# A change to a kernel

A Trainium2 kernel in raw Bass. Each change is traced through the code before it is run; then its result is given, and at the end why.

## The inputs

From the reference program:

~~~python
kernel_name = 'mk_xattn_ffn_d1_seqx_r2_6088c4'
~~~

The reference program's inputs, by name, type and shape:

~~~text
x: float32 [2, 2048, 512]
ctx_1024: float32 [2, 128, 512]
mask_Bx1xSxS2_fk0: float32 [2, 1, 2048, 128]
L0_xattn_wq_w: float32 [512, 512]
L0_xattn_wq_b: float32 [512]
L0_xattn_wk_w: float32 [512, 512]
L0_xattn_wk_b: float32 [512]
L0_xattn_wv_w: float32 [512, 512]
L0_xattn_wv_b: float32 [512]
L0_xattn_wo_w: float32 [512, 512]
L0_xattn_wo_b: float32 [512]
L0_ffn_w_freq_real: float32 [512, 512]
L0_ffn_w_freq_imag: float32 [512, 512]
L0_ffn_bias: float32 [512]
~~~

## The kernel

This version passes the check below.

~~~python
from contextlib import ExitStack
import concourse.bass as bass
from concourse import mybir
ALU = mybir.AluOpType
ACT = mybir.ActivationFunctionType
AX = mybir.AxisListType
F32 = mybir.dt.float32
F32R = mybir.dt.float32r
F16 = mybir.dt.float16
D = 512
NB = 2
S = 2048
KEYS = 128
CH = 256
NC = NB * S // CH
NS = 4 * NC
V0, V1 = -12, NS + 14
NEG = 1e9
MASK_SCALE = 1e-9 / 32.0 ** 0.5
EPS = 1e-5
NX = 6
NM = 3
NZ = 3
NO = 6
def plan():
    fills, slots = [], {}
    early = {
        -10: [("CT", 0), ("CT", 1)],
        -9: [("K", 0)],
        -8: [("K", 1)],
        -7: [("V", 0), ("V", 1)],
        -3: [("U", 0)], -2: [("U", 1)], -1: [("U", 2)], 0: [("U", 3)],
        3: [("M", 0)], 4: [("M", 1)], 5: [("M", 2)], 6: [("M", 3)],
    }
    for v in range(V0, V1):
        c, r = divmod(v, 4)
        g = {
            0: [("Q", c + 1, 0), ("WO", c - 2, 1)],
            1: [("Q", c + 1, 1), ("T2", c - 2, 0), ("FF", c - 3, 1)],
            2: [("XT", c + 2, 0), ("T2", c - 2, 1), ("FF", c - 2, 0)],
            3: [("XT", c + 2, 1), ("WO", c - 1, 0)],
        }[r]
        g = [f for f in g if 0 <= f[1] < NC] + early.get(v, [])
        base = len(fills)
        fills += g
        gs = [("G", base + i) for i in range(len(g))]
        items = [("S", v, 0), ("S", v, 1)] if 0 <= v < NS else []
        items += gs[:1]
        if 0 <= v - 2 < NS:
            items += [("PT", v - 2, 0), ("PT", v - 2, 1)]
        items += gs[1:2]
        if 0 <= v - 3 < NS:
            items += [("PV", v - 3)]
        items += gs[2:]
        slots[v] = (items, [base + i for i in range(len(g))])
    return fills, slots
def build(nc, x, ctx_in, mask, wq, bq, wk, bk, wv, bv, wo, bo, lparts, tables, bf, eye, out):
    fills, slots = plan()
    at = {f: n for n, f in enumerate(fills)}
    with ExitStack() as stack:
        def sem(name):
            return stack.enter_context(nc.semaphore(name))
        base = 16512
        top = nc.sbuf_usable_end
        stack.enter_context(nc.sbuf_tensor("arena", [128, (top - base) // 4 - 16], F32))
        pos = [base]
        def sb(name, shape, dt, where=None):
            n = 2 if dt == F16 else 4
            for s in shape[1:]:
                n *= s
            n = (n + 31) // 32 * 32
            a = pos[0] if where is None else where
            if where is None:
                pos[0] += n
            assert a + n <= top, (name, a + n, top)
            return nc.alloc_sbuf_tensor_at(name, shape, dt, offset=a), a
        xs, _ = sb("xs", [128, NX, 2, D], F32)
        xn, _ = sb("xn", [128, 2, D], F32)
        xth, _ = sb("xth", [128, 4, CH], F32R)
        xtl, _ = sb("xtl", [128, 4, CH], F32R)
        wqh, _ = sb("wqh", [128, 4, D], F32R)
        wql, _ = sb("wql", [128, 4, D], F32R)
        woh, _ = sb("woh", [128, 4, D], F32R)
        wol, _ = sb("wol", [128, 4, D], F32R)
        mh, _ = sb("mh", [128, 4, D], F32R)
        ml, _ = sb("ml", [128, 4, D], F32R)
        qh, _ = sb("qh", [128, 4, CH], F16)
        ql, _ = sb("ql", [128, 4, CH], F16)
        qs0, _ = sb("qs0", [128, 4, 4, CH], F16)
        qs1, a_qs1 = sb("qs1", [128, 4, 4, CH], F16)
        qs = [qs0, qs1]
        ks, _ = sb("ks", [128, 4, 4, NB, KEYS], F16)
        vs, _ = sb("vs", [128, NB, D], F32)
        ones, _ = sb("ones", [128, 128], F32)
        ident, _ = sb("ident", [128, 128], F32)
        ms, _ = sb("ms", [128, NM, 2, KEYS], F32)
        zs, a_zs = sb("zs", [128, NZ, 2, 4, KEYS], F32)
        pt, a_pt = sb("pt", [128, 2, 4, CH], F32)
        rec, _ = sb("rec", [128, 2, CH], F32)
        cn, _ = sb("cn", [128, 2, CH], F32)
        ch, a_ch = sb("ch", [128, 2, 4, CH], F32R)
        cl, _ = sb("cl", [128, 2, 4, CH], F32R)
        x1, _ = sb("x1", [128, NO, D], F32)
        x1n, _ = sb("x1n", [128, 2, D], F32)
        x1h, a_x1h = sb("x1h", [128, 2, 4, 128], F32R)
        x1l, _ = sb("x1l", [128, 2, 4, 128], F32R)
        bob, _ = sb("bob", [128, D], F32)
        bfb, _ = sb("bfb", [128, D], F32)
        bqc, _ = sb("bqc", [128, 4], F32)
        bkc, _ = sb("bkc", [128, 4], F32)
        bvr, _ = sb("bvr", [1, D], F32)
        half, _ = sb("half", [128, 2], F32)
        st1, _ = sb("st1", [128, 2, 6], F32)
        ag1, _ = sb("ag1", [128, 2, 2, 2], F32)
        sm1, _ = sb("sm1", [128, 2, 3, 2], F32)
        st2, _ = sb("st2", [128, 2, 6], F32)
        ag2, _ = sb("ag2", [128, 2, 2], F32)
        sm2, _ = sb("sm2", [128, 2, 4], F32)
        nmin, _ = sb("nmin", [128, 4, 8], F32)
        nbias, _ = sb("nbias", [128, 4, 8], F32)
        us, a_us = sb("us", [128, 4, D], F32)
        wvs, a_wv = sb("wvs", [128, 4, D], F32)
        wks, _ = sb("wks", [128, 4, D], F32, a_zs)
        cxs, _ = sb("cxs", [128, NB, D], F32, a_zs + 8192)
        cxt, _ = sb("cxt", [128, NB, 4, KEYS], F32, a_pt)
        kh, _ = sb("kh", [128, 4, NB, KEYS], F16, a_qs1)
        kl, _ = sb("kl", [128, 4, NB, KEYS], F16, a_qs1 + 2048)
        lp, _ = sb("lp", [128, 16, 512], F32, a_ch)
        tb, _ = sb("tb", [128, 4, D], F32, a_x1h)
        wqs, _ = sb("wqs", [128, 4, D], F32, a_us)
        wos, _ = sb("wos", [128, 4, D], F32, a_wv)
        bank = [stack.enter_context(nc.psum_tensor(f"bank{i}", [128, 512], F32)) for i in range(8)]
        A, PB, CX, G = bank[0:3], bank[3:5], bank[5], bank[6:8]
        d_x = [sem(f"d_x{i}") for i in range(NX)]
        d_m = [sem(f"d_m{i}") for i in range(NM)]
        d_q = [sem(f"d_q{i}") for i in range(2)]
        d_o = [sem(f"d_o{i}") for i in range(NO)]
        d_eye, d_cx, d_wq, d_wk, d_wv, d_wo = (sem(f"d_{n}") for n in ("eye", "cx", "wq", "wk", "wv", "wo"))
        d_b, d_lp, d_tb, d_ks = (sem(f"d_{n}") for n in ("b", "lp", "tb", "ks"))
        g_done, sc_done, pt_done, pv_done = (sem(n) for n in ("g_done", "sc_done", "pt_done", "pv_done"))
        g_hi, ex_done, pt_copied, ch_done = (sem(n) for n in ("g_hi", "ex_done", "pt_copied", "ch_done"))
        w_hi = sem("w_hi")
        g_free, tt_done, eq_done, mn_done = (sem(n) for n in ("g_free", "tt_done", "eq_done", "mn_done"))
        rc_done, cn_done, s1_done, a1_done, s2_done, a2_done, w_lo = (
            sem(n) for n in ("rc_done", "cn_done", "s1_done", "a1_done", "s2_done", "a2_done", "w_lo"))
        p_const, p_ms, p_nb, p_cl, p_n1, p_xb, p_n2, p_x1b, p_sm, p_l = (
            sem(n) for n in ("p_const", "p_ms", "p_nb", "p_cl", "p_n1", "p_xb", "p_n2", "p_x1b", "p_sm", "p_l"))
        hi_count = {}
        for n, f in enumerate(fills):
            if f[0] in ("XT", "Q", "T2", "M", "K"):
                hi_count[n] = len(hi_count) + 1
        def tile_of(c, t):
            return 2 * c + t
        x_d = x.rearrange("b (c t p) d -> p (b c) t d", t=2, p=128)
        m_d = mask.rearrange("b o (c t p) k -> p (b o c) t k", t=2, p=128)
        o_d = out.rearrange("b (n p) d -> p (b n) d", p=128)
        def w_view(w):
            return w.rearrange("(k p) n -> p k n", p=128)
        block = stack.enter_context(nc.Block())
        @block.sync
        def _(sp):
            def load_x(c):
                if c >= NX:
                    sp.wait_ge(g_free, at["WO", c - NX, 1] + 1)
                sp.dma_start(xs[:, c % NX], x_d[:, c]).then_inc(d_x[c % NX], 16)
            def load_mask(c):
                if c >= NM:
                    sp.wait_ge(tt_done, 2 * (4 * (c - NM) + 3) + 2)
                sp.dma_start(ms[:, c % NM], m_d[:, c]).then_inc(d_m[c % NM], 16)
            def stack_q(c):
                sp.wait_ge(g_free, at["Q", c, 1] + 1)
                if c == 1:
                    sp.wait_ge(d_ks, 12 * 16)
                if c >= 2:
                    sp.wait_ge(sc_done, 2 * (4 * (c - 2) + 3) + 2)
                for j in range(4):
                    for k, src in enumerate((qh, ql, qh)):
                        sp.dma_start(qs[c % 2][32 * k:32 * k + 32, :, j, :],
                                     src[32 * j:32 * j + 32, :, :]).then_inc(d_q[c % 2], 16)
            def store(c, t):
                n = tile_of(c, t)
                sp.wait_ge(g_free, at["FF", c, t] + 1)
                sp.dma_start(o_d[:, n], x1[:, n % NO, :]).then_inc(d_o[n % NO], 16)
            load_x(0)
            sp.dma_start(ident[:], eye).then_inc(d_eye, 16)
            sp.dma_start(cxs[:], ctx_in.rearrange("b k d -> k b d")).then_inc(d_cx, 16)
            sp.dma_start(wks[:], w_view(wk)).then_inc(d_wk, 16)
            sp.dma_start(wqs[:], w_view(wq)).then_inc(d_wq, 16)
            sp.dma_start(bqc[:], bq).then_inc(d_b, 16)
            sp.dma_start(bkc[:], bk).then_inc(d_b, 16)
            sp.dma_start(bvr[:], bv.rearrange("(o n) -> o n", o=1)).then_inc(d_b, 16)
            sp.dma_start(bob[:], bo.rearrange("(o n) -> o n", o=1).broadcast_to([128, D])).then_inc(d_b, 16)
            sp.dma_start(bfb[:], bf.rearrange("(o n) -> o n", o=1).broadcast_to([128, D])).then_inc(d_b, 16)
            sp.dma_start(wvs[:], w_view(wv)).then_inc(d_wv, 16)
            load_x(1)
            load_mask(0)
            for i in range(4):
                sp.dma_start(lp[:, 4 * i:4 * i + 4, :], lparts[:, 4 * i:4 * i + 4, :]).then_inc(d_lp, 16)
            sp.dma_start(tb[:], tables).then_inc(d_tb, 16)
            load_x(2)
            sp.wait_ge(g_free, at["K", 1] + 1)
            for j in range(4):
                for k, src in enumerate((kh, kh, kl)):
                    sp.dma_start(ks[32 * k:32 * k + 32, :, j, :, :].rearrange("p g b k -> p g (b k)"),
                                 src[32 * j:32 * j + 32].rearrange("p g b k -> p g (b k)")).then_inc(d_ks, 16)
            sp.wait_ge(g_done, at["V", 1] + 1)
            sp.dma_start(wos[:], w_view(wo)).then_inc(d_wo, 16)
            for v in range(V0, V1):
                c, r = divmod(v, 4)
                if r == 2 and 0 <= c + 1 < NC:
                    stack_q(c + 1)
                if r == 0 and 3 <= c + 3 < NC:
                    load_x(c + 3)
                if r == 0 and 1 <= c + 1 < NC:
                    load_mask(c + 1)
                if r == 3 and 0 <= c - 2 < NC:
                    store(c - 2, 0)
                if r == 2 and 0 <= c - 3 < NC:
                    store(c - 3, 1)
            for i in range(NO):
                sp.wait_ge(d_o[i], 16 * len(range(i, 2 * NC, NO)))
        @block.tensor
        def _(pe):
            def split_mm(o, pairs):
                mm = []
                for (h, l), (m, n) in pairs:
                    mm += [(h, m), (h, n), (l, m)]
                for i, (a, b) in enumerate(mm):
                    last = pe.matmul(o, a, b, start=(i == 0), stop=(i == len(mm) - 1))
                return last
            def full_mm(o, pairs):
                for i, (a, b) in enumerate(pairs):
                    last = pe.matmul(o, a, b, start=(i == 0), stop=(i == len(pairs) - 1))
                return last
            def fill(n):
                kind, c, *rest = fills[n]
                f = rest[0] if rest else 0
                o = G[n % 2]
                if n >= 2:
                    pe.wait_ge(g_free, n - 1)
                if kind == "CT":
                    if c == 0:
                        pe.wait_ge(d_eye, 16)
                        pe.wait_ge(d_cx, 16)
                    for k in range(4):
                        last = pe.transpose(o[:, 128 * k:128 * k + 128], cxs[:, c, 128 * k:128 * k + 128], ident[:])
                elif kind == "K":
                    pe.wait_ge(d_wk, 16)
                    pe.wait_ge(g_free, at["CT", 1] + 1)
                    for i in range(2):
                        g = 2 * c + i
                        last = full_mm(o[:, 256 * i:256 * i + 256],
                                       [(wks[:, k, 128 * g:128 * g + 128], cxt[:, :, k, :]) for k in range(4)])
                elif kind == "V":
                    pe.wait_ge(d_wv, 16)
                    pe.wait_ge(d_b, 5 * 16)
                    pe.wait_ge(p_const, 1)
                    last = full_mm(o[:], [(cxt[:, c, k, :], wvs[:, k, :]) for k in range(4)]
                                   + [(ones[0:1, :], bvr[:])])
                elif kind == "U":
                    pe.wait_ge(p_l, 12)
                    pe.wait_ge(d_tb, 16)
                    u, dt = divmod(c, 2)
                    pairs = []
                    for part in range(2):
                        for k in range(2):
                            lhs = lp[:, 4 * (2 * u + part), 256 * k + 128 * dt:256 * k + 128 * dt + 128]
                            pairs.append((lhs, tb[:, 2 * part + k, :]))
                    last = full_mm(o[:], pairs)
                elif kind == "M":
                    pe.wait_ge(g_free, at["U", 3] + 1)
                    last = full_mm(o[:], [(us[:, k, 128 * c:128 * c + 128], tb[:, k, :]) for k in range(4)])
                elif kind == "XT":
                    pe.wait_ge(p_n1, 2 * c + 2)
                    for i in range(2):
                        for t in range(2):
                            a = 256 * i + 128 * t
                            k = 2 * f + i
                            last = pe.transpose(o[:, a:a + 128], xn[:, t, 128 * k:128 * k + 128], ident[:])
                elif kind == "Q":
                    pe.wait_ge(w_lo, 1)
                    pe.wait_ge(g_free, at["XT", c, 1] + 1)
                    for i in range(2):
                        g = slice(128 * (2 * f + i), 128 * (2 * f + i) + 128)
                        last = split_mm(o[:, 256 * i:256 * i + 256],
                                        [((wqh[:, k, g], wql[:, k, g]), (xth[:, k, :], xtl[:, k, :]))
                                         for k in range(4)])
                elif kind == "WO":
                    pe.wait_ge(w_lo, 2)
                    pe.wait_ge(ch_done, 4 * c + 4)
                    pe.wait_ge(p_cl, 4 * c + 4)
                    g = slice(128 * f, 128 * f + 128)
                    last = split_mm(o[:], [((ch[:, c % 2, k, g], cl[:, c % 2, k, g]), (woh[:, k, :], wol[:, k, :]))
                                           for k in range(4)])
                elif kind == "T2":
                    pe.wait_ge(p_n2, tile_of(c, f) + 1)
                    for k in range(4):
                        last = pe.transpose(o[:, 128 * k:128 * k + 128], x1n[:, f, 128 * k:128 * k + 128], ident[:])
                elif kind == "FF":
                    pe.wait_ge(g_free, max(at["T2", c, f], at["M", 3]) + 1)
                    last = split_mm(o[:], [((x1h[:, f, k, :], x1l[:, f, k, :]), (mh[:, k, :], ml[:, k, :]))
                                           for k in range(4)])
                last.then_inc(g_done, 1)
            def scores(s, t):
                n = 2 * s + t
                c, g = divmod(s, 4)
                if s == 0:
                    pe.wait_ge(d_ks, 12 * 16)
                if g == 0:
                    pe.wait_ge(d_q[c % 2], 12 * 16 * (c // 2 + 1))
                if n >= 3:
                    pe.wait_ge(tt_done, n - 2)
                for j in range(4):
                    last = pe.matmul(A[n % 3][:, 128 * j:128 * j + 128], qs[c % 2][0:96, g, j, 128 * t:128 * t + 128],
                                     ks[0:96, g, j, c // (NC // NB), :], start=True, stop=True)
                last.then_inc(sc_done, 1)
            def turn(s, f):
                n = 2 * s + f
                pe.wait_ge(ex_done, s + 1)
                if n >= 2:
                    pe.wait_ge(pt_copied, n - 1)
                for i in range(2):
                    for t in range(2):
                        a = 256 * i + 128 * t
                        last = pe.transpose(PB[f][:, a:a + 128], zs[:, s % NZ, t, 2 * f + i, :], ident[:])
                last.then_inc(pt_done, 1)
            def weigh(s):
                c, g = divmod(s, 4)
                b = c // (NC // NB)
                pe.wait_ge(pt_copied, 2 * s + 2)
                if s >= 1:
                    pe.wait_ge(cn_done, s)
                else:
                    pe.wait_ge(g_free, at["V", 1] + 1)
                for half_, lhs in enumerate((None, ones)):
                    for j in range(4):
                        h = 32 * (4 * g + j)
                        w = vs[:, b, h:h + 32] if lhs is None else ones[:, 0:32]
                        last = pe.matmul(CX[32 * j:32 * j + 32, 256 * half_:256 * half_ + 256], w,
                                         pt[:, s % 2, j, :], start=True, stop=True)
                last.then_inc(pv_done, 1)
            for v in range(V0, V1):
                for item in slots[v][0]:
                    if item[0] == "S":
                        scores(*item[1:])
                    elif item[0] == "G":
                        fill(item[1])
                    elif item[0] == "PT":
                        turn(*item[1:])
                    else:
                        weigh(item[1])
        @block.scalar
        def _(act):
            def hi(n):
                if n not in hi_count:
                    return
                kind, c, *rest = fills[n]
                f = rest[0] if rest else 0
                src = G[n % 2]
                act.wait_ge(g_done, n + 1)
                if kind == "XT":
                    last = act.copy(xth[:, 2 * f:2 * f + 2, :], src[:])
                elif kind == "T2":
                    last = act.copy(x1h[:, f, :, :], src[:])
                elif kind == "M":
                    last = act.copy(mh[:, c, :], src[:])
                elif kind == "K":
                    if c == 0:
                        act.wait_ge(d_b, 5 * 16)
                    for i in range(2):
                        g = 2 * c + i
                        last = act.activation(kh[:, g], src[:, 256 * i:256 * i + 256].rearrange(
                            "p (b k) -> p b k", b=NB), ACT.Identity, bias=bkc[:, g:g + 1])
                elif kind == "Q":
                    if f == 0 and c >= 1:
                        act.wait_ge(d_q[(c - 1) % 2], 12 * 16 * ((c - 1) // 2 + 1))
                    for i in range(2):
                        g = 2 * f + i
                        last = act.activation(qh[:, g, :], src[:, 256 * i:256 * i + 256], ACT.Identity,
                                              bias=bqc[:, g:g + 1])
                last.then_inc(g_hi, 1)
            def exps(s, t):
                if t == 0:
                    act.wait_ge(p_nb, s + 1)
                for j in range(4):
                    z = zs[:, s % NZ, t, j, :]
                    last = act.activation(z, z, ACT.Exp, bias=nbias[:, s % 4, 4 * t + j:4 * t + j + 1], scale=-NEG)
                if t == 1:
                    last.then_inc(ex_done, 1)
            def copy_pt(s, f):
                act.wait_ge(pt_done, 2 * s + f + 1)
                if f == 0 and s >= 2:
                    act.wait_ge(pv_done, s - 1)
                act.copy(pt[:, s % 2, 2 * f:2 * f + 2, :], PB[f][:]).then_inc(pt_copied, 1)
            def ctx_hi(s):
                c, g = divmod(s, 4)
                act.wait_ge(cn_done, s + 1)
                if g == 0 and c >= 2:
                    act.wait_ge(g_done, at["WO", c - 2, 1] + 1)
                act.copy(ch[:, c % 2, g, :], cn[:, s % 2, :]).then_inc(ch_done, 1)
            for v in range(V0, V1):
                g = slots[v][1]
                if v == -9:
                    act.wait_ge(d_wq, 16)
                    act.copy(wqh[:], wqs[:]).then_inc(w_hi, 1)
                if v == 1:
                    act.wait_ge(d_wo, 16)
                    act.copy(woh[:], wos[:]).then_inc(w_hi, 1)
                if 0 <= v - 2 < NS:
                    copy_pt(v - 2, 0)
                for n in g[:1]:
                    hi(n)
                if 0 <= v - 2 < NS:
                    copy_pt(v - 2, 1)
                if 0 <= v - 1 < NS:
                    exps(v - 1, 0)
                for n in g[1:2]:
                    hi(n)
                if 0 <= v - 3 < NS:
                    ctx_hi(v - 3)
                if 0 <= v - 1 < NS:
                    exps(v - 1, 1)
                for n in g[2:]:
                    hi(n)
        @block.vector
        def _(dve):
            def lo(n):
                kind, c, *rest = fills[n]
                f = rest[0] if rest else 0
                src = G[n % 2]
                if n in hi_count:
                    dve.wait_ge(g_hi, hi_count[n])
                else:
                    dve.wait_ge(g_done, n + 1)
                if kind == "CT":
                    last = dve.tensor_copy(cxt[:, c], src[:].rearrange("p (k n) -> p k n", k=4))
                elif kind == "V":
                    last = dve.tensor_copy(vs[:, c, :], src[:])
                elif kind == "U":
                    last = dve.tensor_scalar(us[:, c, :], src[:], 1.0 / D, None, ALU.mult)
                elif kind == "M":
                    last = dve.tensor_tensor(ml[:, c, :], src[:], mh[:, c, :].bitcast(F32), ALU.subtract)
                elif kind == "XT":
                    last = dve.tensor_tensor(xtl[:, 2 * f:2 * f + 2, :],
                                             src[:].rearrange("p (k n) -> p k n", k=2),
                                             xth[:, 2 * f:2 * f + 2, :].bitcast(F32), ALU.subtract)
                elif kind == "T2":
                    last = dve.tensor_tensor(x1l[:, f, :, :], src[:].rearrange("p (k n) -> p k n", k=4),
                                             x1h[:, f, :, :].bitcast(F32), ALU.subtract)
                elif kind == "K":
                    for i in range(2):
                        g = 2 * c + i
                        last = dve.scalar_tensor_tensor(
                            out=kl[:, g], in0=src[:, 256 * i:256 * i + 256].rearrange("p (b k) -> p b k", b=NB),
                            scalar=bkc[:, g:g + 1], in1=kh[:, g], op0=ALU.add, op1=ALU.subtract)
                elif kind == "Q":
                    for i in range(2):
                        g = 2 * f + i
                        last = dve.scalar_tensor_tensor(
                            out=ql[:, g, :], in0=src[:, 256 * i:256 * i + 256], scalar=bqc[:, g:g + 1],
                            in1=qh[:, g, :], op0=ALU.add, op1=ALU.subtract)
                elif kind == "WO":
                    n1 = tile_of(c, f)
                    dve.wait_ge(p_xb, n1 + 1)
                    if n1 >= NO:
                        dve.wait_ge(d_o[n1 % NO], 16 * (n1 // NO))
                    last = dve.tensor_tensor(x1[:, n1 % NO, :], src[:], xs[:, c % NX, f, :], ALU.add)
                elif kind == "FF":
                    n1 = tile_of(c, f)
                    dve.wait_ge(p_x1b, n1 + 1)
                    last = dve.tensor_tensor(x1[:, n1 % NO, :], src[:], x1[:, n1 % NO, :], ALU.add)
                last.then_inc(g_free, 1)
            def mask_mul(s, t):
                n = 2 * s + t
                c = s // 4
                dve.wait_ge(sc_done, n + 1)
                dve.wait_ge(p_ms, c + 1)
                if t == 0 and s >= NZ:
                    dve.wait_ge(pt_done, 2 * (s - NZ) + 2)
                dve.tensor_tensor(zs[:, s % NZ, t], A[n % 3][:].rearrange("p (h k) -> p h k", h=4),
                                  ms[:, c % NM, t, :].unsqueeze(1).broadcast_to([128, 4, KEYS]),
                                  ALU.mult).then_inc(tt_done, 1)
            def zero_to_neg(s):
                z = zs[:, s % NZ].rearrange("p t h k -> p (t h k)")
                dve.wait_ge(tt_done, 2 * s + 2)
                dve.scalar_tensor_tensor(out=z, in0=z, scalar=0.0, in1=z, op0=ALU.is_equal,
                                         op1=ALU.subtract).then_inc(eq_done, 1)
            def least(s):
                dve.wait_ge(eq_done, s + 1)
                dve.tensor_reduce(nmin[:, s % 4, :], zs[:, s % NZ].rearrange("p t h k -> p (t h) k"),
                                  AX.X, ALU.min).then_inc(mn_done, 1)
            def ctx_norm(s):
                dve.wait_ge(pv_done, s + 1)
                dve.reciprocal(rec[:, s % 2, :], CX[:, 256:512]).then_inc(rc_done, 1)
                if s >= 2:
                    dve.wait_ge(ch_done, s - 1)
                    dve.wait_ge(p_cl, s - 1)
                dve.wait_ge(rc_done, s + 1)
                dve.tensor_tensor(cn[:, s % 2, :], CX[:, 0:256], rec[:, s % 2, :], ALU.mult).then_inc(cn_done, 1)
            def stats1(c, t):
                n = tile_of(c, t)
                if t == 0:
                    dve.wait_ge(d_x[c % NX], 16 * (c // NX + 1))
                    if c >= 2:
                        dve.wait_ge(p_n1, 2 * (c - 2) + 2)
                dve.bn_stats(st1[:, t, :], xs[:, c % NX, t, :]).then_inc(s1_done, 1)
                dve.wait_ge(s1_done, n + 1)
                dve.bn_aggr(ag1[:, c % 2, t, :], st1[:, t, :]).then_inc(a1_done, 1)
            def stats2(c, t):
                n = tile_of(c, t)
                dve.wait_ge(g_free, at["WO", c, t] + 1)
                if n >= 2:
                    dve.wait_ge(p_n2, n - 1)
                dve.bn_stats(st2[:, t, :], x1[:, n % NO, :]).then_inc(s2_done, 1)
                dve.wait_ge(s2_done, n + 1)
                dve.bn_aggr(ag2[:, t, :], st2[:, t, :]).then_inc(a2_done, 1)
            for v in range(V0, V1):
                c, r = divmod(v, 4)
                g = slots[v][1]
                if v == -9:
                    dve.wait_ge(w_hi, 1)
                    dve.tensor_tensor(wql[:], wqs[:], wqh[:].bitcast(F32), ALU.subtract).then_inc(w_lo, 1)
                if v == 1:
                    dve.wait_ge(w_hi, 2)
                    dve.tensor_tensor(wol[:], wos[:], woh[:].bitcast(F32), ALU.subtract).then_inc(w_lo, 1)
                if 0 <= v < NS:
                    mask_mul(v, 0)
                    mask_mul(v, 1)
                for n in g[:1]:
                    lo(n)
                if 0 <= v < NS:
                    zero_to_neg(v)
                for n in g[1:2]:
                    lo(n)
                if 0 <= v < NS:
                    least(v)
                if 0 <= v - 3 < NS:
                    ctx_norm(v - 3)
                for n in g[2:]:
                    lo(n)
                if r == 3 and 0 <= c + 3 < NC:
                    stats1(c + 3, 0)
                if r == 0 and 0 <= c + 2 < NC:
                    stats1(c + 2, 1)
                if r == 3 and 0 <= c - 1 < NC:
                    stats2(c - 1, 0)
                if r == 0 and 0 <= c - 2 < NC:
                    stats2(c - 2, 1)
        @block.gpsimd
        def _(pool):
            small = [0]
            def step(ins):
                small[0] += 1
                ins.then_inc(p_sm, 1)
                pool.wait_ge(p_sm, small[0])
            def norm1(c):
                pool.wait_ge(a1_done, 2 * c + 2)
                a, m = ag1[:, c % 2], sm1[:, c % 2]
                step(pool.tensor_scalar(m[:, 0, :], a[:, :, 1], EPS, None, ALU.add))
                step(pool.tensor_tensor(m[:, 1, :], m[:, 0, :], half[:], ALU.pow))
                step(pool.tensor_scalar(m[:, 2, :], a[:, :, 0], -1.0, None, ALU.mult))
                if c >= 1:
                    pool.wait_ge(g_done, at["XT", c - 1, 1] + 1)
                for t in range(2):
                    pool.tensor_scalar(xn[:, t, :], xs[:, c % NX, t, :], m[:, 2, t:t + 1], m[:, 1, t:t + 1],
                                       ALU.add, ALU.mult).then_inc(p_n1, 1)
            def add_bo(c, t):
                if c == 0 and t == 0:
                    pool.wait_ge(d_b, 5 * 16)
                pool.wait_ge(p_n1, 2 * c + t + 1)
                z = xs[:, c % NX, t, :]
                pool.tensor_tensor(z, z, bob[:], ALU.add).then_inc(p_xb, 1)
            def norm2(c, t):
                n = tile_of(c, t)
                pool.wait_ge(a2_done, n + 1)
                m = sm2[:, t]
                step(pool.tensor_scalar(m[:, 0:1], ag2[:, t, 1:2], EPS, None, ALU.add))
                step(pool.tensor_tensor(m[:, 1:2], m[:, 0:1], half[:, 0:1], ALU.pow))
                step(pool.tensor_scalar(m[:, 2:3], ag2[:, t, 0:1], -1.0, None, ALU.mult))
                if n >= 2:
                    pool.wait_ge(g_done, at["T2", c - 1, t] + 1)
                z = x1[:, n % NO, :]
                pool.tensor_scalar(x1n[:, t, :], z, m[:, 2:3], m[:, 1:2], ALU.add, ALU.mult).then_inc(p_n2, 1)
                pool.wait_ge(p_n2, n + 1)
                pool.tensor_tensor(z, z, bfb[:], ALU.add).then_inc(p_x1b, 1)
            def scale_mask(c):
                pool.wait_ge(d_m[c % NM], 16 * (c // NM + 1))
                z = ms[:, c % NM]
                pool.tensor_scalar(z, z, MASK_SCALE, None, ALU.mult).then_inc(p_ms, 1)
            def bias(s):
                pool.wait_ge(mn_done, s + 1)
                if s >= 4:
                    pool.wait_ge(ex_done, s - 3)
                pool.tensor_scalar(nbias[:, s % 4, :], nmin[:, s % 4, :], NEG, None, ALU.mult).then_inc(p_nb, 1)
            def ctx_lo(s):
                c, g = divmod(s, 4)
                pool.wait_ge(ch_done, s + 1)
                pool.tensor_tensor(cl[:, c % 2, g, :], cn[:, s % 2, :], ch[:, c % 2, g, :].bitcast(F32),
                                   ALU.subtract).then_inc(p_cl, 1)
            def fold():
                n = [0]
                def op(i, j, o):
                    n[0] += 1
                    pool.tensor_tensor(lp[:, i, :], lp[:, i, :], lp[:, j, :], o).then_inc(p_l, 1)
                    pool.wait_ge(p_l, n[0])
                pool.wait_ge(d_lp, 4 * 16)
                for q, (o1, o2) in enumerate(((ALU.add, ALU.add), (ALU.subtract, ALU.add),
                                              (ALU.add, ALU.subtract), (ALU.subtract, ALU.subtract))):
                    op(4 * q, 4 * q + 1, o1)
                    op(4 * q + 2, 4 * q + 3, o1)
                    op(4 * q, 4 * q + 2, o2)
            pool.memset(ones[:], 1.0).then_inc(p_const, 1)
            pool.memset(half[:], -0.5).then_inc(p_const, 1)
            pool.wait_ge(p_const, 2)
            for v in range(V0, V1):
                c, r = divmod(v, 4)
                if v == -7:
                    fold()
                if 0 <= v - 3 < NS:
                    ctx_lo(v - 3)
                if r == 0 and 0 <= c - 2 < NC:
                    norm2(c - 2, 0)
                if r == 1 and 0 <= c - 2 < NC:
                    norm2(c - 2, 1)
                if r == 0 and 0 <= c + 2 < NC:
                    norm1(c + 2)
                if r == 2 and 0 <= c + 1 < NC:
                    scale_mask(c + 1)
                if 0 <= v < NS:
                    bias(v)
                if r == 1 and 0 <= c + 2 < NC:
                    add_bo(c + 2, 0)
                if r == 2 and 0 <= c + 2 < NC:
                    add_bo(c + 2, 1)
def host_layout(wr, wi):
    import numpy as np
    n = D // 2
    k = np.arange(n)
    p, q = k, (D - k) % D
    z = np.zeros((n, n), wr.dtype)
    def four(m):
        return [m[np.ix_(p, p)].copy(), m[np.ix_(q, p)].copy(), m[np.ix_(p, q)].copy(), m[np.ix_(q, q)].copy()]
    l1 = four(wr)
    a, b, c, d = four(wi)
    a[0], b[0], c[0], d[0] = wr[n, p], z[0], wr[n, q], z[0]
    l2 = [a, b, c, d]
    c, d, a, b = four(wi)
    a[:, 0], b[:, 0], c[:, 0], d[:, 0] = wr[p, n], wr[q, n], z[0], z[0]
    l3 = [a, b, c, d]
    a, b, c, d = four(wr)
    a[0], b[0], c[0], d[0] = wi[n, q], wi[n, p], z[0], z[0]
    a[:, 0], b[:, 0], c[:, 0], d[:, 0] = wi[p, n], wi[q, n], z[0], z[0]
    a[0, 0], b[0, 0] = wr[n, n], z[0, 0]
    l4 = [a, b, c, d]
    parts = np.stack([m.reshape(2, 128, n).transpose(1, 0, 2).reshape(128, 2 * n) for m in l1 + l2 + l3 + l4], 1)
    return np.ascontiguousarray(parts)
def dft_tables():
    import numpy as np
    n = D // 2
    kj = np.outer(np.arange(n), np.arange(D)) % D
    c, s = np.cos(2 * np.pi * kj / D), np.sin(2 * np.pi * kj / D)
    c[0] = 0.5
    s[0] = 1.0 - 2.0 * (np.arange(D) % 2)
    t = np.concatenate([c, s]).astype(np.float32).reshape(4, 128, D).transpose(1, 0, 2)
    return np.ascontiguousarray(t)
def kernel(x, ctx_1024, mask_Bx1xSxS2_fk0, L0_xattn_wq_w, L0_xattn_wq_b, L0_xattn_wk_w, L0_xattn_wk_b,
           L0_xattn_wv_w, L0_xattn_wv_b, L0_xattn_wo_w, L0_xattn_wo_b, L0_ffn_w_freq_real,
           L0_ffn_w_freq_imag, L0_ffn_bias):
    import numpy as np
    import concourse.bacc as bacc
    from concourse.bass_utils import run_bass_kernel_spmd
    nc = bacc.Bacc("TRN2", target_bir_lowering=False, num_devices=1)
    arrays = {
        "in_x": x, "in_ctx": ctx_1024, "in_mask": mask_Bx1xSxS2_fk0,
        "in_wq": L0_xattn_wq_w, "in_bq": L0_xattn_wq_b, "in_wk": L0_xattn_wk_w, "in_bk": L0_xattn_wk_b,
        "in_wv": L0_xattn_wv_w, "in_bv": L0_xattn_wv_b, "in_wo": L0_xattn_wo_w, "in_bo": L0_xattn_wo_b,
        "in_lparts": host_layout(np.asarray(L0_ffn_w_freq_real), np.asarray(L0_ffn_w_freq_imag)),
        "in_tables": dft_tables(), "in_bf": L0_ffn_bias, "in_eye": np.eye(128, dtype=np.float32),
    }
    for n in ("in_bq", "in_bk"):
        arrays[n] = np.asarray(arrays[n]).reshape(4, 128).T
    arrays = {n: np.ascontiguousarray(a) for n, a in arrays.items()}
    args = [nc.dram_tensor(n, a.shape, mybir.dt.from_np(a.dtype), kind="ExternalInput").ap()
            for n, a in arrays.items()]
    args.append(nc.dram_tensor("out_0", (NB, S, D), F32, kind="ExternalOutput").ap())
    build(nc, *args)
    r = run_bass_kernel_spmd(nc, [arrays], core_ids=[0])
    return r.results[0]["out_0"]
~~~

## The check

Each version is built for the chip and then run in the instruction-level simulator with its race detector on. The run must end, and the outputs must be finite and agree with the reference within bounds. A version can fail by a data race, a semaphore race, a deadlock, NaN or inf, wrong values, a read of memory that it has not written, or a refusal by the build. The simulator fills memory that was never written with NaN and refuses most reads of bytes that still belong to an earlier tile.

## Change 1, to the kernel above

~~~diff
--- before.py
+++ after.py
@@ -14,14 +14,14 @@
 CH = 256
 NC = NB * S // CH
 NS = 4 * NC
-V0, V1 = -12, NS + 14
+V0, V1 = -13, NS + 15
 NEG = 1e9
 MASK_SCALE = 1e-9 / 32.0 ** 0.5
 EPS = 1e-5
 NX = 6
 NM = 3
 NZ = 3
-NO = 6
+NO = 4
 def plan():
     fills, slots = [], {}
     early = {
@@ -35,19 +35,20 @@
     for v in range(V0, V1):
         c, r = divmod(v, 4)
         g = {
-            0: [("Q", c + 1, 0), ("WO", c - 2, 1)],
-            1: [("Q", c + 1, 1), ("T2", c - 2, 0), ("FF", c - 3, 1)],
-            2: [("XT", c + 2, 0), ("T2", c - 2, 1), ("FF", c - 2, 0)],
-            3: [("XT", c + 2, 1), ("WO", c - 1, 0)],
+            0: [("Q", c + 1, 1), ("WO", c - 2, 0), ("XT", c + 2, 0)],
+            1: [("WO", c - 2, 1), ("XT", c + 2, 1)],
+            2: [("Q", c + 2, 0), ("T2", c - 2, 0), ("FF", c - 3, 1)],
+            3: [("T2", c - 2, 1), ("FF", c - 2, 0)],
         }[r]
         g = [f for f in g if 0 <= f[1] < NC] + early.get(v, [])
         base = len(fills)
         fills += g
         gs = [("G", base + i) for i in range(len(g))]
-        items = [("S", v, 0), ("S", v, 1)] if 0 <= v < NS else []
-        items += gs[:1]
+        items = gs[:1]
         if 0 <= v - 2 < NS:
             items += [("PT", v - 2, 0), ("PT", v - 2, 1)]
+        if 0 <= v + 1 < NS:
+            items += [("S", v + 1, 0), ("S", v + 1, 1)]
         items += gs[1:2]
         if 0 <= v - 3 < NS:
             items += [("PV", v - 3)]
@@ -97,11 +98,12 @@
         zs, a_zs = sb("zs", [128, NZ, 2, 4, KEYS], F32)
         pt, a_pt = sb("pt", [128, 2, 4, CH], F32)
         rec, _ = sb("rec", [128, 2, CH], F32)
-        cn, _ = sb("cn", [128, 2, CH], F32)
         ch, a_ch = sb("ch", [128, 2, 4, CH], F32R)
         cl, _ = sb("cl", [128, 2, 4, CH], F32R)
         x1, _ = sb("x1", [128, NO, D], F32)
         x1n, _ = sb("x1n", [128, 2, D], F32)
+        rzb, _ = sb("rzb", [128, 2, 8, 32], F32)
+        cn, _ = sb("cn", [128, 2, CH], F32)
         x1h, a_x1h = sb("x1h", [128, 2, 4, 128], F32R)
         x1l, _ = sb("x1l", [128, 2, 4, 128], F32R)
         bob, _ = sb("bob", [128, D], F32)
@@ -118,6 +120,8 @@
         sm2, _ = sb("sm2", [128, 2, 4], F32)
         nmin, _ = sb("nmin", [128, 4, 8], F32)
         nbias, _ = sb("nbias", [128, 4, 8], F32)
+        zsum, _ = sb("zsum", [128, 4, 8], F32)
+        rz, _ = sb("rz", [128, 4, 8], F32)
         us, a_us = sb("us", [128, 4, D], F32)
         wvs, a_wv = sb("wvs", [128, 4, D], F32)
         wks, _ = sb("wks", [128, 4, D], F32, a_zs)
@@ -126,6 +130,7 @@
         kh, _ = sb("kh", [128, 4, NB, KEYS], F16, a_qs1)
         kl, _ = sb("kl", [128, 4, NB, KEYS], F16, a_qs1 + 2048)
         lp, _ = sb("lp", [128, 16, 512], F32, a_ch)
+        assert a_ch + 32768 == a_x1h
         tb, _ = sb("tb", [128, 4, D], F32, a_x1h)
         wqs, _ = sb("wqs", [128, 4, D], F32, a_us)
         wos, _ = sb("wos", [128, 4, D], F32, a_wv)
@@ -139,12 +144,12 @@
         d_b, d_lp, d_tb, d_ks = (sem(f"d_{n}") for n in ("b", "lp", "tb", "ks"))
         g_done, sc_done, pt_done, pv_done = (sem(n) for n in ("g_done", "sc_done", "pt_done", "pv_done"))
         g_hi, ex_done, pt_copied, ch_done = (sem(n) for n in ("g_hi", "ex_done", "pt_copied", "ch_done"))
-        w_hi = sem("w_hi")
+        w_hi, rc_done = sem("w_hi"), sem("rc_done")
         g_free, tt_done, eq_done, mn_done = (sem(n) for n in ("g_free", "tt_done", "eq_done", "mn_done"))
-        rc_done, cn_done, s1_done, a1_done, s2_done, a2_done, w_lo = (
-            sem(n) for n in ("rc_done", "cn_done", "s1_done", "a1_done", "s2_done", "a2_done", "w_lo"))
-        p_const, p_ms, p_nb, p_cl, p_n1, p_xb, p_n2, p_x1b, p_sm, p_l = (
-            sem(n) for n in ("p_const", "p_ms", "p_nb", "p_cl", "p_n1", "p_xb", "p_n2", "p_x1b", "p_sm", "p_l"))
+        rz_done, cn_done, s1_done, a1_done, s2_done, a2_done, w_lo = (
+            sem(n) for n in ("rz_done", "cn_done", "s1_done", "a1_done", "s2_done", "a2_done", "w_lo"))
+        p_const, p_ms, p_nb, p_cl, p_n1, p_xb, p_n2, p_x1b, p_sm, p_l, p_rz = (
+            sem(n) for n in ("p_const", "p_ms", "p_nb", "p_cl", "p_n1", "p_xb", "p_n2", "p_x1b", "p_sm", "p_l", "p_rz"))
         hi_count = {}
         for n, f in enumerate(fills):
             if f[0] in ("XT", "Q", "T2", "M", "K"):
@@ -207,15 +212,15 @@
             sp.dma_start(wos[:], w_view(wo)).then_inc(d_wo, 16)
             for v in range(V0, V1):
                 c, r = divmod(v, 4)
-                if r == 2 and 0 <= c + 1 < NC:
+                if r == 1 and 0 <= c + 1 < NC:
                     stack_q(c + 1)
-                if r == 0 and 3 <= c + 3 < NC:
-                    load_x(c + 3)
+                if r == 2 and 3 <= c + 4 < NC:
+                    load_x(c + 4)
                 if r == 0 and 1 <= c + 1 < NC:
                     load_mask(c + 1)
-                if r == 3 and 0 <= c - 2 < NC:
-                    store(c - 2, 0)
-                if r == 2 and 0 <= c - 3 < NC:
+                if r == 0 and 0 <= c - 3 < NC:
+                    store(c - 3, 0)
+                if r == 3 and 0 <= c - 3 < NC:
                     store(c - 3, 1)
             for i in range(NO):
                 sp.wait_ge(d_o[i], 16 * len(range(i, 2 * NC, NO)))
@@ -332,12 +337,14 @@
                     pe.wait_ge(cn_done, s)
                 else:
                     pe.wait_ge(g_free, at["V", 1] + 1)
-                for half_, lhs in enumerate((None, ones)):
-                    for j in range(4):
-                        h = 32 * (4 * g + j)
-                        w = vs[:, b, h:h + 32] if lhs is None else ones[:, 0:32]
-                        last = pe.matmul(CX[32 * j:32 * j + 32, 256 * half_:256 * half_ + 256], w,
-                                         pt[:, s % 2, j, :], start=True, stop=True)
+                pe.wait_ge(p_rz, s + 1)
+                for t in range(2):
+                    pe.transpose(CX[:, 256 + 128 * t:384 + 128 * t],
+                                 rzb[:, s % 2, 4 * t:4 * t + 4, :], ident[:])
+                for j in range(4):
+                    h = 32 * (4 * g + j)
+                    last = pe.matmul(CX[32 * j:32 * j + 32, 0:256], vs[:, b, h:h + 32],
+                                     pt[:, s % 2, j, :], start=True, stop=True)
                 last.then_inc(pv_done, 1)
             for v in range(V0, V1):
                 for item in slots[v][0]:
@@ -384,7 +391,9 @@
                     act.wait_ge(p_nb, s + 1)
                 for j in range(4):
                     z = zs[:, s % NZ, t, j, :]
-                    last = act.activation(z, z, ACT.Exp, bias=nbias[:, s % 4, 4 * t + j:4 * t + j + 1], scale=-NEG)
+                    i = 4 * t + j
+                    last = act.activation(z, z, ACT.Exp, bias=nbias[:, s % 4, i:i + 1], scale=-NEG,
+                                          accum_out=zsum[:, s % 4, i:i + 1])
                 if t == 1:
                     last.then_inc(ex_done, 1)
             def copy_pt(s, f):
@@ -392,6 +401,9 @@
                 if f == 0 and s >= 2:
                     act.wait_ge(pv_done, s - 1)
                 act.copy(pt[:, s % 2, 2 * f:2 * f + 2, :], PB[f][:]).then_inc(pt_copied, 1)
+            def copy_rec(s):
+                act.wait_ge(pv_done, s + 1)
+                act.copy(rec[:, s % 2, :], CX[:, 256:512]).then_inc(rc_done, 1)
             def ctx_hi(s):
                 c, g = divmod(s, 4)
                 act.wait_ge(cn_done, s + 1)
@@ -406,20 +418,21 @@
                 if v == 1:
                     act.wait_ge(d_wo, 16)
                     act.copy(woh[:], wos[:]).then_inc(w_hi, 1)
-                if 0 <= v - 2 < NS:
-                    copy_pt(v - 2, 0)
+                if 0 <= v - 4 < NS:
+                    ctx_hi(v - 4)
+                if 0 <= v - 1 < NS:
+                    exps(v - 1, 0)
                 for n in g[:1]:
                     hi(n)
                 if 0 <= v - 2 < NS:
+                    copy_pt(v - 2, 0)
                     copy_pt(v - 2, 1)
                 if 0 <= v - 1 < NS:
-                    exps(v - 1, 0)
+                    exps(v - 1, 1)
                 for n in g[1:2]:
                     hi(n)
                 if 0 <= v - 3 < NS:
-                    ctx_hi(v - 3)
-                if 0 <= v - 1 < NS:
-                    exps(v - 1, 1)
+                    copy_rec(v - 3)
                 for n in g[2:]:
                     hi(n)
         @block.vector
@@ -489,13 +502,13 @@
                 dve.wait_ge(eq_done, s + 1)
                 dve.tensor_reduce(nmin[:, s % 4, :], zs[:, s % NZ].rearrange("p t h k -> p (t h) k"),
                                   AX.X, ALU.min).then_inc(mn_done, 1)
+            def recip(s):
+                dve.wait_ge(ex_done, s + 1)
+                dve.reciprocal(rz[:, s % 4, :], zsum[:, s % 4, :]).then_inc(rz_done, 1)
             def ctx_norm(s):
-                dve.wait_ge(pv_done, s + 1)
-                dve.reciprocal(rec[:, s % 2, :], CX[:, 256:512]).then_inc(rc_done, 1)
+                dve.wait_ge(rc_done, s + 1)
                 if s >= 2:
-                    dve.wait_ge(ch_done, s - 1)
                     dve.wait_ge(p_cl, s - 1)
-                dve.wait_ge(rc_done, s + 1)
                 dve.tensor_tensor(cn[:, s % 2, :], CX[:, 0:256], rec[:, s % 2, :], ALU.mult).then_inc(cn_done, 1)
             def stats1(c, t):
                 n = tile_of(c, t)
@@ -523,28 +536,28 @@
                 if v == 1:
                     dve.wait_ge(w_hi, 2)
                     dve.tensor_tensor(wol[:], wos[:], woh[:].bitcast(F32), ALU.subtract).then_inc(w_lo, 1)
+                if 0 <= v - 2 < NS:
+                    recip(v - 2)
                 if 0 <= v < NS:
                     mask_mul(v, 0)
                     mask_mul(v, 1)
+                if 0 <= v - 4 < NS:
+                    ctx_norm(v - 4)
+                if 0 <= v < NS:
+                    zero_to_neg(v)
                 for n in g[:1]:
                     lo(n)
                 if 0 <= v < NS:
-                    zero_to_neg(v)
-                for n in g[1:2]:
+                    least(v)
+                for n in g[1:]:
                     lo(n)
-                if 0 <= v < NS:
-                    least(v)
-                if 0 <= v - 3 < NS:
-                    ctx_norm(v - 3)
-                for n in g[2:]:
-                    lo(n)
-                if r == 3 and 0 <= c + 3 < NC:
+                if r == 1 and 0 <= c + 3 < NC:
                     stats1(c + 3, 0)
-                if r == 0 and 0 <= c + 2 < NC:
-                    stats1(c + 2, 1)
-                if r == 3 and 0 <= c - 1 < NC:
-                    stats2(c - 1, 0)
+                if r == 2 and 0 <= c + 3 < NC:
+                    stats1(c + 3, 1)
                 if r == 0 and 0 <= c - 2 < NC:
+                    stats2(c - 2, 0)
+                if r == 1 and 0 <= c - 2 < NC:
                     stats2(c - 2, 1)
         @block.gpsimd
         def _(pool):
@@ -592,6 +605,11 @@
                 if s >= 4:
                     pool.wait_ge(ex_done, s - 3)
                 pool.tensor_scalar(nbias[:, s % 4, :], nmin[:, s % 4, :], NEG, None, ALU.mult).then_inc(p_nb, 1)
+            def spread(s):
+                pool.wait_ge(rz_done, s + 1)
+                if s >= 2:
+                    pool.wait_ge(pv_done, s - 1)
+                pool.tensor_copy(rzb[:, s % 2], rz[:, s % 4, :].unsqueeze(2).broadcast_to([128, 8, 32])).then_inc(p_rz, 1)
             def ctx_lo(s):
                 c, g = divmod(s, 4)
                 pool.wait_ge(ch_done, s + 1)
@@ -616,21 +634,23 @@
                 c, r = divmod(v, 4)
                 if v == -7:
                     fold()
-                if 0 <= v - 3 < NS:
-                    ctx_lo(v - 3)
-                if r == 0 and 0 <= c - 2 < NC:
+                if 0 <= v - 2 < NS:
+                    spread(v - 2)
+                if 0 <= v - 4 < NS:
+                    ctx_lo(v - 4)
+                if r == 1 and 0 <= c - 2 < NC:
                     norm2(c - 2, 0)
-                if r == 1 and 0 <= c - 2 < NC:
+                if r == 2 and 0 <= c - 2 < NC:
                     norm2(c - 2, 1)
-                if r == 0 and 0 <= c + 2 < NC:
-                    norm1(c + 2)
+                if r == 3 and 0 <= c + 3 < NC:
+                    norm1(c + 3)
                 if r == 2 and 0 <= c + 1 < NC:
                     scale_mask(c + 1)
                 if 0 <= v < NS:
                     bias(v)
-                if r == 1 and 0 <= c + 2 < NC:
-                    add_bo(c + 2, 0)
-                if r == 2 and 0 <= c + 2 < NC:
+                if r == 3 and 0 <= c + 3 < NC:
+                    add_bo(c + 3, 0)
+                if r == 0 and 0 <= c + 2 < NC:
                     add_bo(c + 2, 1)
 def host_layout(wr, wi):
     import numpy as np
~~~

### Trace

1. Hunks in order.
- V0,V1 = -13, NS+15. NO goes 6 to 4.
- `plan`: fill slots move; PE scores move to one slot earlier (`("S", v + 1, ...)`).
- Layout: `cn` moves, `rzb` is new, `zsum`/`rz` are new, and an assert is added on `a_ch + 32768`.
- Semaphores: `rz_done` and `p_rz` are new; `rc_done` becomes ACT's.
- SP: stack_q at r=1, load_x(c+4) at r=2, stores at r=0 and r=3 for c-3.
- PE `weigh`: waits for `p_rz`, and two transposes of `rzb` replace the `ones` matmuls.
- ACT: `accum_out=zsum`, `copy_rec`, new order, ctx_hi at v-4.
- DVE: `recip`; ctx_norm at v-4 without its pv_done and ch_done waits; stats slots move.
- Pool: `spread`, ctx_lo at v-4, norm and add_bo slots move.

2. Layout. ch 8192 + cl 8192 + x1 4·2048=8192 + x1n 4096 + rzb 2·8·32·4=2048 + cn 2048 = 32768, so the assert holds. x1 shrinks by 4096, while rzb adds 2048 and zsum/rz add 256, so the total falls. d_o loses two semaphores and two names are added.

3. Does `lp` still live when its new tenants write? rzb is lp[14] and cn is lp[15]. U reads only lp[0,4,8,12]; lp[14] and lp[15] are touched only by fold, whose every op is waited through p_l on Pool, the engine that writes rzb. cn is first written by ctx_norm(0), behind rc_done, pv_done and p_rz, hence after fold. ch is written at slot 4, after weigh(0) in slot 3; U3 is in slot 0. x1 is first written at slot 8. tb is last read by M3 at slot 6, and x1h is first written at slot 10.

4. Fill list by hand: -10 CT0,CT1; -9 K0; -8 XT(0,0),K1; -7 XT(0,1),V0,V1; -6 Q(0,0); -4 Q(0,1),XT(1,0); -3 XT(1,1),U0; -2 Q(1,0),U1; -1 U2; 0 Q(1,1),XT(2,0),U3; 8 Q(3,1),WO(0,0),XT(4,0). hi_count follows n, and ACT and DVE walk g in order. XT(c+1,0) shares a slot with Q(c,1) but stands after it. ACT's `g_done >= n+1` for XT covers Q's reads of xth, because matmuls complete in program order. xtl follows g_hi.

5. Inputs. stats1(c) is at 4c-11 and 4c-10, norm1(c) at 4c-9, XT(c) at 4c-8 and 4c-7, Q(c) at 4c-6 and 4c-4. norm1(c) waits for XT(c-1,1), slot 4c-11. add_bo(c,0) is at 4c-9 behind p_n1 2c+1, and add_bo(c,1) at 4c-8. load_x(3) is at v=-2, before stats1(3,0) at v=1. load_x(6) is at v=10, waiting for WO(0,1) at v=9. The order is satisfiable.

6. Q staging. stack_q(c) is at 4c-3 behind Q(c,1) at 4c-4, and needs the scores of c-2, the last of which is in PE slot 4c-6. Scores of c first run in slot 4c-1. hi(Q(c,0)) at 4c-6 waits for stack_q(c-1) at 4c-7. Before it SP may sit in store(c-5,0), whose FF is at 4c-9. For c=0: stack at -3, scores at -1, with d_ks waited for. Each d_q wait precedes the next increment on that semaphore, since the next stack waits for sc_done or a later g_free.

7. Steady slot v, deadlock question. PE's S(v+1,1) waits `tt_done >= 2v+1`, mask_mul(v,0). That needs recip(v-2) first, i.e. ex_done v-1 from ACT slot v-1, and pt_done 2(v-3)+2 from PE slot v-1. Neither depends on PE slot v. PE's PV(v-3) needs cn_done v-3 from DVE slot v, which stands before lo(g0) and needs copy_rec(v-4) of ACT slot v-1. It also needs p_rz v-2 from Pool slot v-1. ACT's ctx_hi(v-4) needs that same ctx_norm. exps(v-1) needs bias(v-1), Pool slot v-1. gs[2] waits for lo(g0), which stands behind nothing from PE later than gs[0]. No cycle appears.

8. CX. weigh(s) writes all of CX after cn_done s. ctx_norm(s-1) itself waited for rc_done s, so ACT's copy is finished too. ACT reads CX after pv_done, and DVE reads after rc_done, so the two readers never overlap in the bank, a collision the Trainium skill says even two reads raise. The final matmul's pv_done covers the transposes, since PE completes in order. Each transpose owns 128 columns, and `start=True` clears bits, not data, so the reciprocals stay.

9. Removed waits in ctx_norm. The pv_done wait is covered by rc_done. The ch_done s-1 wait: ctx_lo(s-2) waited for ch_done s-1 before p_cl s-1, so it is implied. rec[s%2]: copy_rec(s) follows weigh(s), which follows cn_done s, so ctx_norm(s-2) has read it.

10. zsum[s%4] is rewritten by exps(s), after bias(s), which Pool runs after spread(s-4), which waited for the recip. rz[s%4] is rewritten by recip(s) after ctx_norm(s-3), which stands behind p_rz s-2, so spread(s-4) is complete. rzb[s%2] waits pv_done s-1, weigh(s-2). Each Q7 core reads and writes its own partitions.

11. Values. zsum index 4t+j is the sum for head j, query tile t. rzb[:,4t:4t+4,:] transposed puts 32 copies of head j on rows 32j..32j+31 and queries in columns 128t. That matches CX[32j, 0:256]. The minimum subtraction leaves exp(0)=1 in each row, so no zero divisor. The `[128,4,32]` operand of transpose is contiguous and 128 wide; passing code gives transpose only 2-D inputs. Whether the builder checks rank is not printed, so this stays open.

12. x1 ring of four. WO(c,0) at 4c+8 waits for the store of tile n-4, (c-2,0): FF at 4c+3, store at SP 4c+4. WO(c,1) at 4c+9: FF at 4c+6, store at 4c+7. The counts 16·(n//4) agree, and the final wait is 8·16 each. stats2 is at 4c+8 and 4c+9 after the WO lo in its slot; norm2 at 4c+9 and 4c+10; T2 at 4c+10 and 4c+11; FF(c,0) at 4c+11 and FF(c,1) at 4c+14. T2(c,1) at 4c+11 follows FF(c-1,1) at 4c+10, so x1h is free. ctx_hi(4c) at slot 4c+4 waits for WO(c-2,1), slot 4c+1.

13. Tail: the last store is v=4·15+15=75, and V1-1=78. ctx_lo(63) is at 67. All work falls inside the range.

14. Weighing: no race, cycle or wrong value was found. The riskiest new access is the `rzb` transpose into CX, closed for ordering by `pe.wait_ge(p_rz, s + 1)` and the cn_done wait, with the 3-D operand form as the residual build risk. The forecast is a pass.

Verdict before the run: it passes the check (chance of passing: 84 in 100).

### Result

The version passed the check.

## Why change 1 passed

A near version failed with a data race:

~~~text
RaceCondition: Single-core race (core 0)
WRITE(tb_103) without proper synchronization with prior op WRITE(lp_102) that updates d_lp to 64, but this WRITE only waited on d_lp >= 0. Both are SDMA packets (numbered per (queue, engine) ring, over the whole run, in the order their producers registered them): prior is packets on HWDGE queue of SP (qSPDynamicHW) engines 0,1,2,3,4,5,6,7,8,9,10,11,12,13,14,15 (#16 on engine 0); current is packets on HWDGE queue of SP (qSPDynamicHW) engines 0,1,2,3,4,5,6,7,8,9,10,11,12,13,14,15 (#17 on engine 0): same ring (engine 0), but no packet from #16 up to (not including) #17 carries DMB or WB, and a bi [cut]
[cut]
~~~

From that version to this one:

~~~diff
--- before.py
+++ after.py
@@ -99,9 +99,10 @@
         pt, a_pt = sb("pt", [128, 2, 4, CH], F32)
         rec, _ = sb("rec", [128, 2, CH], F32)
-        cn, _ = sb("cn", [128, 2, CH], F32)
         ch, a_ch = sb("ch", [128, 2, 4, CH], F32R)
         cl, _ = sb("cl", [128, 2, 4, CH], F32R)
         x1, _ = sb("x1", [128, NO, D], F32)
         x1n, _ = sb("x1n", [128, 2, D], F32)
+        rzb, _ = sb("rzb", [128, 2, 8, 32], F32)
+        cn, _ = sb("cn", [128, 2, CH], F32)
         x1h, a_x1h = sb("x1h", [128, 2, 4, 128], F32R)
         x1l, _ = sb("x1l", [128, 2, 4, 128], F32R)
@@ -122,5 +123,4 @@
         zsum, _ = sb("zsum", [128, 4, 8], F32)
         rz, _ = sb("rz", [128, 4, 8], F32)
-        rzb, _ = sb("rzb", [128, 2, 8, 32], F32)
         us, a_us = sb("us", [128, 4, D], F32)
         wvs, a_wv = sb("wvs", [128, 4, D], F32)
@@ -131,4 +131,5 @@
         kl, _ = sb("kl", [128, 4, NB, KEYS], F16, a_qs1 + 2048)
         lp, _ = sb("lp", [128, 16, 512], F32, a_ch)
+        assert a_ch + 32768 == a_x1h
         tb, _ = sb("tb", [128, 4, D], F32, a_x1h)
         wqs, _ = sb("wqs", [128, 4, D], F32, a_us)
~~~

The easiest place to break is the overlay at `a_ch`. `lp` is `[128, 16, 512]` F32, 32768 bytes per partition, and `tb` sits at `a_x1h`. In the passing kernel ch 8192, cl 8192, x1 12288 and x1n 4096 add to exactly 32768. `NO = 4` cuts x1 to 8192, so those four give only 28672.

In the near version `cn` lies before `ch` and `rzb` after the overlay. `tb` therefore starts 4096 bytes inside `lp`, on `lp[14]` and `lp[15]`. The message names that pair: the `tb` load and the prior `lp` load that brings `d_lp` to 64, with only `d_lp >= 0` waited for. The rule is the Trainium skill's DMA page: a DMA's write is not ordered after an earlier DMA's write on the same queue, and the ordering between them comes from a wait on the earlier one's completion semaphore. A wait for `d_lp` at 64 before the `tb` load would not have been enough: the `tb` load could replace two parts before the fold used them, or the fold's write of `lp[14]` could damage `tb`. The load would have to wait for the fold itself, `p_l` at 12 (neither was run).

This version places `rzb` (2048) and `cn` (2048) between `x1n` and `x1h`. The sum is 32768 again, and `assert a_ch + 32768 == a_x1h` pins it. The two new tenants are first written behind the fold: `rzb` on Pool after its `p_l` waits, `cn` behind `rc_done`, which follows `p_rz`.

On a chip. No chip run of this version is shown, and a pass in the simulator leaves that open.

The trace in hindsight. The forecast was right. Step 2 decided it by recounting 32768 bytes, and step 3 checked the tenants. Neither said that without the filler the `lp` and `tb` loads would collide.

Step 3 is false in "lp[14] and lp[15] are touched only by fold": the load `sp.dma_start(lp[:, 4 * i:4 * i + 4, :], ...)` with i = 3 writes both too. The fold waits for `d_lp` at 64 before using them, so the conclusion stands.

The slot numbers, semaphore counts and the end at 75 against 78 recount correctly. Step 11 left open whether the builder takes the 3-D `rzb[:, s % 2, 4 * t:4 * t + 4, :]` in a transpose; the result settles that for this build and simulator. No step rested on left-out lines.

To carry over. When a ring inside an overlaid region shrinks or a buffer moves out of it, add up the bytes again from the overlay's base to the next overlay, and check that two startup DMA loads on one queue do not overlap.
